# A change to a kernel

A Trainium2 kernel in Tile. Each change is traced through the code before it is run; then its result is given, and at the end why.

## The inputs

The reference program's inputs, by name, type and shape:

~~~text
L0_attn_hidden_states: float32 [8, 512, 256]
L0_attn_attention_mask: float32 [4, 256]
L0_attn_rel_embeddings: float32 [128, 256]
L0_attn_Wq: float32 [256, 256]
L0_attn_bq: float32 [256]
L0_attn_Wk: float32 [256, 256]
L0_attn_bk: float32 [256]
L0_attn_Wv: float32 [256, 256]
L0_attn_bv: float32 [256]
L0_attn_Wo: float32 [256, 256]
L0_attn_bo: float32 [256]
L0_attn_ln_scale: float32 [256]
L0_attn_ln_bias: float32 [256]
L0_ffn_W1: float32 [1024, 256]
L0_ffn_b1: float32 [1024]
L0_ffn_W2: float32 [256, 1024]
L0_ffn_b2: float32 [256]
L0_ffn_scale: float32 []
L1_attn_Wqkv: float32 [768, 256]
L1_attn_bqkv: float32 [768]
L1_attn_Wproj: float32 [256, 256]
L1_attn_bproj: float32 [256]
L1_ffn_router_weight: float32 [32, 256]
L1_ffn_router_bias: float32 [32]
L1_ffn_gate_w: float32 [32, 128, 256]
L1_ffn_up_w: float32 [32, 128, 256]
L1_ffn_down_w: float32 [32, 256, 128]
L1_ffn_shared_gate_w: float32 [256, 256]
L1_ffn_shared_up_w: float32 [256, 256]
L1_ffn_shared_down_w: float32 [256, 256]
~~~

## The kernel

This version passes the check below. Parts that the changes do not touch are left out, as marked.

~~~python
from collections import deque
from contextlib import ExitStack
from functools import partial
import numpy as np
import concourse.bass as bass
import concourse.tile as tile
from concourse import mybir
from concourse._compat import with_exitstack
from concourse.masks import make_identity
F32 = mybir.dt.float32
I32 = mybir.dt.int32
U32 = mybir.dt.uint32
# ... lines 13 to 15 left out
PSUM = bass.MemoryType.PSUM
DRAM = bass.MemoryType.DRAM
P = 128
B, S, H = 8, 512, 256
NT = S // P
NK = H // P
NH, HD = 16, 16
# ... lines 23 to 31 left out
NE = 32
TOPK = 4
# ... lines 34 to 37 left out
NS = NTOK * TOPK // P + NE
TILES = 8
ROW = 264
def _batch_norm_stats(nc, pool, tiles, eps, mhalf):
    n = len(tiles)
    mv = pool.tile([P, n, 2], F32, tag=f"mv{n}", name="mv")
    for i, t in enumerate(tiles):
# ... lines 45 to 56 left out
        self.nc, self.pattern, self.n = nc, pattern, 0
    def __call__(self, out, in_):
        on = self.pattern[self.n % len(self.pattern)]
        self.n += 1
        if on == "a":
            self.nc.scalar.copy(out, in_)
        else:
            self.nc.vector.tensor_copy(out, in_)
def _transpose_rows(nc, psum, evac, outT, tiles, ident):
    n = len(tiles)
    for k in range(NK):
        pt = psum.tile([P, S], F32, tag="misc", name="pt")
        for i, t in enumerate(tiles):
            nc.tensor.transpose(pt[:, i * P : (i + 1) * P], t[:, k * P : (k + 1) * P], ident)
        evac(outT[:, k, :], pt[:, : n * P])
def _l0_attention(nc, tc, a, x, ident, mhalf, carry, prefetch):
    with ExitStack() as ctx:
        pool = lambda name, bufs, **kw: ctx.enter_context(tc.tile_pool(name=name, bufs=bufs, **kw))
        wp = pool("a_w", 1)
        dram = pool("a_dram", 1, space=DRAM)
        ps_a = pool("a_psa", 2, space=PSUM)
        ps_s = pool("a_pss", 2, space=PSUM)
        ps_t = pool("a_pst", 2, space=PSUM)
        ps_c = pool("a_psc", 1, space=PSUM)
        ps_m = pool("a_psm", 1, space=PSUM)
        evac = _Evacuate(nc)
        wqk = carry.tile([P, 2, NK, NH, 32], F32, tag="w1", name="wqk")
        wq, wk = wqk[:, 0], wqk[:, 1]
        wv = wp.tile([P, NK, H], F32, tag="wv", name="wv")
        wo = carry.tile([P, NC, H], F32, tag="wo", name="wo")
        posw = carry.tile([P, 2, NG, W], F32, tag="w2", name="pos")
        posc, posp = posw[:, 0], posw[:, 1]
        bias = wp.tile([P, 4, NG], F32, tag="bias", name="bias")
        xns = [carry.tile([P, NT, H], F32, tag=f"xn{n}", name=f"xn{n}") for n in range(3)]
        xnT = carry.tile([P, NK, S], F32, tag="xnT0", name="xnT")
        def load(b):
            nc.sync.dma_start(x[b], a["x"][b].rearrange("(t p) c -> p t c", p=P))
        def misc(name):
            if now < 0:
                return ps_t.tile([P, S], F32, tag="pst", name=name)
            return ps_m.tile([P, S], F32, tag="misc", name=name)
        def busy(n, w):
            idle = misc("idle")
            for _ in range(n):
                nc.tensor.matmul(idle, w[:, :P], w[:, :S], start=True, stop=True)
        def turn(b, k):
            pt = misc("pt")
            for t in range(NT):
                nc.tensor.transpose(pt[:, t * P : (t + 1) * P], xns[b % 3][:, t, k * P : (k + 1) * P], ident)
            evac(xnT[:, k, :], pt)
        now = -1
        shift = [dram.tile([4 * P, 2 * W], F32, tag=f"shift{n}", name=f"shift{n}") for n in range(NSHIFT)]
        sm, rows = {}, {}
        vs = [wp.tile([P, NT, 2, NH // 2, 2 * HD], F32, tag=f"v{n}", name=f"v{n}") for n in range(2)]
        winc, cleared = [None] * (2 * NT), list(vs)
        for p in range(2):
            for i, width in ((0, S + 2 * P), (1, S + 3 * P)):
                w = wp.tile([P, 2, width], F32, tag=f"winc{i}{p}", name="winc")
                cleared.append(w)
                winc[2 * i + p], winc[2 * (NT - 1 - i) + p] = w[:, :, :S], w[:, :, width - S :]
        def values(b, t):
            pv = misc("pv")
            for k in range(NK):
                nc.tensor.matmul(
                    pv[:, :H], xnT[:, k, t * P : (t + 1) * P], wv[:, k, :], start=k == 0, stop=k == NK - 1
                )
            by_head = lambda w: w.rearrange("p (h d) -> p h d", d=HD)
            for o in range(2):
                s = slice(o * H // 2, (o + 1) * H // 2)
                nc.vector.tensor_tensor(
                    vs[b % 2][:, t, o, :, HD * o : HD * o + HD], by_head(pv[:, s]), by_head(rows["bv"][:, s]), ALU.add
                )
        def projection(b, g):
            pqs = {}
            def half(w, n, scale, part):
                if part == 0:
                    pq = pqs[n] = misc("pq")
                    for k in range(NK):
                        nc.tensor.matmul(
                            pq,
                            w[:, k, 4 * g : 4 * g + 4, :].rearrange("p h e -> p (h e)"),
                            xnT[:, k, :],
                            start=k == 0,
                            stop=k == NK - 1,
                        )
                    return
                if n == 0:
                    sm[b, g] = [sb.tile([P, S], F32, tag=f"sm{m}", name=f"sm{m}") for m in range(4)]
                for m in (n, n + 1):
                    nc.scalar.activation(sm[b, g][m], pqs[n], AF.Identity, bias=bias[:, m, g : g + 1], scale=scale)
            return [partial(half, wq, 0, -SCALE), partial(half, wk, 2, 1.0)]
        first = projection(0, 0)
        with tc.tile_pool(name="a_pos", bufs=1) as pp:
            b_rows = {n: pp.tile([P, NH, 32], F32, tag=n, name=n) for n in ("bq", "bk")}
            relT = pp.tile([P, NK, P], F32, tag="relT", name="relT")
            oh = pp.tile([P, 2, W], F32, tag="oh", name="oh")
            tail = pp.tile([P, 2], F32, tag="tail", name="tail")
            nc.sync.dma_start(wk.rearrange("p k h e -> p k (h e)"), a["wk_pad"].rearrange("(k p) m -> p k m", p=P))
            nc.sync.dma_start(relT, a["relT"].rearrange("(k p) m -> p k m", p=P))
            nc.scalar.dma_start(b_rows["bk"].rearrange("p h e -> p (h e)"), a["bk_pad"].partition_broadcast(P))
            nc.sync.dma_start(wq.rearrange("p k h e -> p k (h e)"), a["wq_pad"].rearrange("(k p) m -> p k m", p=P))
            nc.scalar.dma_start(b_rows["bq"].rearrange("p h e -> p (h e)"), a["bq_pad"].partition_broadcast(P))
            nc.sync.dma_start(oh, a["onehot"].rearrange("t p w -> p t w"))
            nc.scalar.dma_start(tail, a["tail"])
            nc.sync.dma_start(wv, a["wv"].rearrange("(k p) m -> p k m", p=P))
            for name in ("bv", "bo", "ln_scale", "ln_bias"):
                rows[name] = (wp if name == "bv" else carry).tile([P, H], F32, tag=name, name=name)
            nc.sync.dma_start(rows["bv"], a["bv"].partition_broadcast(P))
            aside = wp.tile([P, 2, P], F32, tag="aside", name="aside")
            nc.sync.dma_start(aside[:, 0, :], a["later"])
            nc.sync.dma_start(aside[:, 1, :], a["earlier"])
            zeros = pp.tile([P, 8 * W], F32, tag="zeros", name="zeros")
            nc.gpsimd.memset(zeros, 0.0)
            for d in shift:
                nc.sync.dma_start(d.rearrange("(p q) w -> p (q w)", p=P), zeros)
            nc.sync.dma_start(wo, a["wo_rows"].rearrange("(g p) m -> p g m", p=P))
            for name in ("bo", "ln_scale", "ln_bias"):
                nc.sync.dma_start(rows[name], a[name].partition_broadcast(P))
            for b in range(1, 5):
                load(b)
            def normalized(pool, b):
                stats = []
                def measure(t):
                    stats.append(_batch_norm_stats(nc, pool, [x[b][:, i, :] for i in (t, t + 1)], 1e-5, mhalf))
                def norm(t):
                    for i in range(2):
                        _normalize(nc, xns[b % 3][:, t + i, :], x[b][:, t + i, :], *stats[t // 2], i)
                return [partial(f, t) for f in (measure, norm) for t in (0, 2)]
            ready = normalized(pp, 0)
            measure, norm = ready[:2], ready[2:]
            def position_keys(lhsT, out):
                ps = misc("pk_ps")
                keys = ps[:, :H].rearrange("p (h d) -> p h d", d=HD)
                for k in range(NK):
                    nc.tensor.matmul(keys, lhsT(k), wk[:, k, :, :HD], start=k == 0, stop=k == NK - 1)
                nc.vector.tensor_tensor(
                    out, keys, b_rows["bk"][:, :, :HD], ALU.add
                )
            pk = pp.tile([P, NH, 32], F32, tag="pk", name="pk")
            ends = []
            def products():
                for (w, name), e0 in (((wq, "bq"), HD), ((wk, "bk"), HD + 2)):
                    for n, f in enumerate(ends):
                        e = e0 + n
                        for part in (w[:, 0], w[:, 1], b_rows[name]):
                            prod = pp.tile([P, NH, HD], F32, tag="prod", name="prod", bufs=4)
                            nc.gpsimd.tensor_tensor(prod, part[:, :, :HD], f, ALU.mult)
                            nc.vector.tensor_reduce(
                                part[:, :, e : e + 1].rearrange("p h e -> p (h e)"), prod, AX.X, ALU.add
                            )
                            yield
            pb = ps_m.tile([P, S], F32, tag="misc", name="pb")
            def bias_columns(n, name, e):
                row = pp.tile([P, NH, 32], F32, tag=f"row{n}", name=f"row{n}")
                nc.scalar.copy(row, b_rows[name])
                nc.gpsimd.memset(row[:, :, e : e + 1], 1.0)
                for g in range(NG):
                    c = NG * n + g
                    nc.tensor.matmul(
                        pb[:, c : c + 1],
                        row[:, 4 * g : 4 * g + 4, :].rearrange("p h e -> p (h e)"),
                        ident[:, 0:1],
                        start=True,
                        stop=True,
                    )
            with tc.manual_schedule():
                nc.vector.memset(pk, 0.0)
                for w in cleared[:3]:
                    nc.vector.memset(w, 0.0)
                busy(3, zeros)
                measure[0]()
                for n, c in enumerate((P - 1, 0)):
                    f = pp.tile([P, NH, HD], F32, tag=f"end{n}", name=f"end{n}")
                    position_keys(lambda k: relT[:, k, c : c + 1].to_broadcast([P, P]), f)
                    ends.append(f)
                position_keys(lambda k: relT[:, k, :], pk[:, :, :HD])
                some = products()
                next(some)
                norm[0]()
                next(some)
                measure[1]()
                next(some)
                norm[1]()
                for g in range(NG):
                    for t, dst in ((0, posc), (1, posp)):
                        pe = ps_a.tile([P, S], F32, tag="psa", name="pe")
                        nc.tensor.matmul(
                            pe[:, :W], pk[:, 4 * g : 4 * g + 4, :].rearrange("p h e -> p (h e)"), oh[:, t, :], start=True, stop=True
                        )
                        nc.scalar.mul(dst[:, g, :], pe[:, :W], (1.0, -SCALE)[t])
                for t, dst in ((0, posc), (1, posp)):
                    nc.vector.tensor_copy(
                        dst[:, :, W - 1], tail[:, t : t + 1].to_broadcast([P, NG])
                    )
                for _ in range(3):
                    next(some)
                turn(0, 0)
                turn(0, 1)
                values(0, 0)
                values(0, 1)
                bias_columns(0, "bq", HD + 2)
                bias_columns(1, "bq", HD + 3)
                for _ in some:
                    pass
                values(0, 2)
                values(0, 3)
                first[0](0)
                bias_columns(2, "bk", HD)
                bias_columns(3, "bk", HD + 1)
                first[1](0)
                flat = bias.rearrange("p n g -> p (n g)")
                nc.vector.tensor_scalar(flat[:, : 2 * NG], pb[:, : 2 * NG], -SCALE, None, ALU.mult)
                nc.vector.tensor_copy(flat[:, 2 * NG :], pb[:, 2 * NG : 4 * NG])
                for w in cleared[3:]:
                    nc.vector.memset(w, 0.0)
        sb = pool("a_sb", 2)
        ctx_ps = ps_c.tile([P, S], F32, tag="ctx", name="ctx_ps")
        def near(i):
            lo, hi = max(0, i - 1), min(NT, i + 2)
            return lo, hi, (lo - i + 1) * P, (hi - i + 1) * P
        steps = [(b, g, i, p) for b in range(B) for g in range(NG) for i in range(NT) for p in range(2)]
        wins, totals = {}, {}
        reads, adds = [], []
        cns = {b: [] for b in range(B)}
        rest = []
        def project(b, g):
            def whole(f):
                f(0)
                f(1)
            return [partial(whole, f) for f in projection(b, g)]
        def heads(p):
            return [slice(32 * r, 32 * r + 32) for r in (2 * p, 2 * p + 1)]
        def strips(u, between=None):
            b, g, i, p = steps[u]
            s = sm[b, g]
            pas = [ps_a.tile([P, S], F32, tag="psa", name="pa") for j in range(2)]
            for t, (src, pos) in enumerate(((s[0], posc), (s[2], posp))):
                for pa, rs in zip(pas, heads(p)):
                    nc.tensor.matmul(
                        pa[:, t * W : (t + 1) * W], src[rs, i * P : (i + 1) * P], pos[rs, g, :], start=True, stop=True
                    )
                if t == 0 and between is not None:
                    between()
            st = sb.tile([P, 4, W], F32, tag="strip", name="strip", bufs=3)
            for j in range(2):
                nc.scalar.copy(st[:, 2 * j : 2 * j + 2, :].rearrange("p t w -> p (t w)"), pas[j])
            own = sb.tile([P, 2, 2, P], F32, tag="own", name="own", bufs=3)
            nc.gpsimd.tensor_tensor(
                own,
                aside.unsqueeze(2).to_broadcast([P, 2, 2, P]),
                st[:, :, W - 1 : W].rearrange("p (j t) o -> p t j o", t=2).to_broadcast([P, 2, 2, P]),
                ALU.mult,
            )
            d = shift[u % NSHIFT]
            nc.sync.dma_start(
                bass.AP(d.tensor, d.offset + P + 1, [[2 * W, P], [2 * W * P, 4], [1, W - 1]]), st[:, :, : W - 1]
            )
            wc = winc[u % (2 * NT)]
            wk_ = sb.tile([P, 2, WIN], F32, tag="winp", name="winp", bufs=8)
            def read():
                lo, hi, c0, c1 = near(i)
                for t, dst in ((1, wk_[:, :, c0:c1]), (0, wc[:, :, lo * P : hi * P])):
                    nc.sync.dma_start(
                        dst,
                        bass.AP(
                            d.tensor,
                            d.offset + t * 2 * W * P + P + c0,
                            [[2 * W - 1, P], [4 * W * P, 2], [1, c1 - c0]],
                        ),
                    )
            def add():
                for t, dst in ((1, wk_[:, :, P : 2 * P]), (0, wc[:, :, i * P : (i + 1) * P])):
                    nc.gpsimd.tensor_tensor(dst, dst, own[:, t], ALU.add)
            reads.append(read)
            adds.append(add)
            if len(reads) > 1:
                reads.pop(0)()
            if len(adds) > 2:
                adds.pop(0)()
            wins[u] = wc, wk_
        def products(n):
            b, g, i, p = steps[n]
            s = sm[b, g]
            scs = [ps_s.tile([P, S], F32, tag="pss", name="sc") for j in range(2)]
            cut = i * P
            def part(side_, c0, c1):
                for sc, rs in zip(scs, heads(p)):
                    nc.tensor.matmul(
                        sc[:, c0:c1], s[side_][rs, cut : cut + P], s[2 + side_][rs, c0:c1], start=c0 == 0, stop=False,
                        skip_group_check=True,
# ... lines 347 to 365 stand in the diff
            low = sb.tile([P, 1], F32, tag="low", name="low", bufs=6)
            nc.vector.tensor_tensor_reduce(e, sc, wins[n][0][:, j, :], 1.0, -LOW, ALU.add, ALU.min, low)
            r = 2 * p + j
            r = 2 * r + g % 2
            nc.scalar.activation(e, e, AF.Exp, bias=low, scale=-1.0, accum_out=totals[b, g // 2][:, i, r : r + 1])
            return e
        def turned(es):
            banks = [ps_t.tile([P, S], F32, tag="pst", name="et_ps") for _ in range(2)]
            for j, e in enumerate(es):
                for m in range(NT):
                    for f, bank in enumerate(banks):
                        rs, c = slice(64 * f, 64 * f + 64), (j * NT + m) * 64
                        nc.tensor.transpose(bank[:, c : c + 64], e[rs, m * P : (m + 1) * P], ident[rs, rs])
            et = sb.tile([P, 2, 2, NT, 64], F32, tag="et", name="et", bufs=4)
            for f, bank in enumerate(banks):
                nc.vector.tensor_copy(et[:, f].rearrange("p j m q -> p (j m q)"), bank)
            return [et[:, :, j] for j in range(2)]
        def weigh(n, ets, part):
            b, g, i, _ = steps[n]
            odd = g % 2 == 1
            for m in range(2 * part, 2 * part + 2):
                for r, et in enumerate(ets):
                    nc.tensor.matmul(
                        ctx_ps[32 * r : 32 * r + 32, i * P : (i + 1) * P],
                        vs[b % 2][:, m, g % 2, g // 2 * 4 + r, :],
                        et[:, :, m, :],
                        start=m == 0 and i == 0 and not odd,
                        stop=m == NT - 1 and odd,
                        skip_group_check=True,
                    )
            if part == 0 or i < NT - 1 or not odd:
                return
            c = carry.tile([P, S], F32, tag="cn", name="cn", bufs=2)
            nc.scalar.copy(c, ctx_ps)
            rec = sb.tile([P, NT, 8], F32, tag="rec", name="rec")
            nc.vector.reciprocal(rec, totals.pop((b, g // 2)))
            wide = sb.tile([P, NT, P], F32, tag="wide", name="wide", bufs=1)
            nc.gpsimd.tensor_copy(
                wide.rearrange("p i (r e) -> p i r e", e=HD), rec.unsqueeze(3).to_broadcast([P, NT, 8, HD])
            )
            quotients[b].append(partial(divide, b, c, wide))
        def divide(b, c, wide):
            spread = ps_m.tile([P, S], F32, tag="misc", name="spread")
            for i in range(NT):
                nc.tensor.transpose(spread[:, i * P : (i + 1) * P], wide[:, i, :], ident)
            nc.vector.tensor_tensor(c, c, spread, ALU.mult)
            cns[b].append(c)
        def finish(b):
            xn = xns[b % 3]
            stats = []
            def out(t, bank, pool):
                po = bank("po")
                for g in range(NC):
                    nc.tensor.matmul(
                        po[:, :H], cns[b][g][:, t * P : (t + 1) * P], wo[:, g, :], start=g == 0, stop=g == NC - 1
                    )
                nc.vector.tensor_tensor(xn[:, t, :], xn[:, t, :], po[:, :H], ALU.add)
                nc.gpsimd.tensor_tensor(xn[:, t, :], xn[:, t, :], rows["bo"], ALU.add)
            def measure(t, bank, pool):
                stats.append(_batch_norm_stats(nc, pool, [xn[:, i, :] for i in (t, t + 1)], 1e-7, mhalf))
            def norm(first, bank, pool):
                for t in (first, first + 1):
                    _normalize(nc, xn[:, t, :], xn[:, t, :], *stats[first // 2], t - first)
                    nc.gpsimd.tensor_tensor(xn[:, t, :], xn[:, t, :], rows["ln_scale"], ALU.mult)
                    nc.gpsimd.tensor_tensor(xn[:, t, :], xn[:, t, :], rows["ln_bias"], ALU.add)
                    nc.gpsimd.tensor_tensor(x[b][:, t, :], x[b][:, t, :], xn[:, t, :], ALU.add)
            return [*[partial(out, t) for t in range(NT)], *[partial(f, t) for f in (measure, norm) for t in (0, 2)]]
        plan, quotients = {}, {b: deque() for b in range(B)}
        def slot(steps, fs):
            for n, f in zip(steps, fs):
                plan.setdefault(n, []).append(f)
        for b in range(B):
            n = 8 * NG * b
            for g in range(1, NG):
                slot((n + 8 * g - 8, n + 8 * g - 7), project(b, g))
            slot((n + 21, n + 35), [lambda b=b: quotients[b].popleft()()] * 2)
            done = finish(b)
            if b + 1 == B:
                rest.extend(done)
                continue
            slot((n + 36, n + 37, n + 38, n + 39, n + 40, n + 41, n + 48, n + 49), [partial(f, misc, sb) for f in done])
            slot((n + 24, n + 25), project(b + 1, 0))
            slot(range(n + 26, n + 30), [partial(values, b + 1, t) for t in range(NT)])
            slot((n + 20, n + 22), [partial(turn, b + 1, k) for k in range(NK)])
            slot((n - 8, n - 7, n, n + 1) if b else (0, 1, 8, 9), normalized(sb, b + 1))
        with tc.manual_schedule():
            for f in first:
                f(1)
            for u in range(AHEAD):
                strips(u)
                if u >= 2:
                    load(3 + u)
                if u < AHEAD - 1:
                    busy(1, posc[:, 0:2].rearrange("p g w -> p (g w)"))
            es, ets = None, deque()
            for now in range(len(steps) + 3):
                n = now
                if n < len(steps):
                    b, g, i, p = steps[n]
                    if (i, p) == (0, 0):
                        if g % 2 == 0:
                            totals[b, g // 2] = sb.tile([P, NT, 8], F32, tag="totals", name="totals", bufs=2)
                    scs, parts = products(n)
                    parts.pop(0)()
                    more = parts.pop() if parts else None
                    if n + AHEAD < len(steps):
                        strips(n + AHEAD, more)
                    else:
                        if more is not None:
                            more()
                        for todo in (reads, adds):
# ... lines 477 to 484 stand in the diff
                        ets.extend(turned(es))
                    es = new
                if n % 2 and len(ets) >= 4:
                    four = [ets.popleft() for _ in range(4)]
                    weigh(n - 3, four, 0)
                elif n % 2 == 0 and n >= 4:
                    weigh(n - 4, four, 1)
                for f in plan.pop(n, ()):
                    f()
                for f in prefetch.get(n - len(steps), ()):
                    f(misc, sb)
            for n in sorted(plan):
                for f in plan[n]:
                    f()
    return rest
class _FFN:
    def __init__(self, nc, tc, a, x, ident, mhalf, carry, dram, rows):
        self.nc, self.tc, self.a, self.x, self.ident, self.mhalf = nc, tc, a, x, ident, mhalf
        self.carry, self.rows = carry, rows
        self.evac = _Evacuate(nc)
        self.b1 = carry.tile([P, NF], F32, tag="b1", name="b1")
        self.b2 = carry.tile([P, H], F32, tag="b2", name="b2")
        self.scale = carry.tile([P, 1], F32, tag="scale", name="scale")
        self.token_rows = [dram.tile([16, H], F32, tag=f"token_rows{n}", name=f"token_rows{n}") for n in range(2)]
        self.xn, self.xnT, self.stats, self.w = {}, {}, {}, {}
    def constants(self, *_):
        nc, a = self.nc, self.a
        nc.sync.dma_start(self.b1, a["b1_col"])
        nc.sync.dma_start(self.b2, a["b2"].partition_broadcast(P))
        nc.sync.dma_start(self.scale, a["lora_scale"].partition_broadcast(P))
    def load(self, *_):
        nc, a = self.nc, self.a
        self.w1 = self.carry.tile([P, NK, FF], F32, tag="w1", name="w1")
        nc.sync.dma_start(self.w1, a["w1T"].rearrange("(k p) m -> p k m", p=P))
    def load2(self, *_):
        nc, a = self.nc, self.a
        self.w2 = self.carry.tile([P, NF, H], F32, tag="w2", name="w2")
        nc.sync.dma_start(self.w2, a["w2T"].rearrange("(k p) m -> p k m", p=P))
    def prefetch(self):
        return {
            -200: [self.constants],
            -12: [self.load],
            -8: [partial(self.measure, 0)],
            -6: [partial(self.norm, 0)],
            -5: [partial(self.turn, 0, 0)],
            -4: [partial(self.turn, 0, 1)],
            -3: [self.spread_first],
            0: [self.load2],
        }
    def measure(self, b, bank, pool):
        self.stats[b] = _batch_norm_stats(
            self.nc, pool, [self.x[b][:, t, :] for t in range(NT)], 1e-5, self.mhalf
        )
    def norm(self, b, bank, pool):
        nc = self.nc
        xn = self.xn[b] = (pool if b else self.carry).tile([P, NT, H], F32, tag="xn" if b else "xn0", name="xn")
        for t in range(NT):
            _normalize(nc, xn[:, t, :], self.x[b][:, t, :], *self.stats[b], t)
            if t == 0:
                nc.sync.dma_start(self.token_rows[b % 2], xn[1:17, 0, :])
    def even_rows(self, b, half, pool, tag):
        even = pool.tile([P, 4, H], F32, tag=tag, name="even")
        rows = self.token_rows[b % 2].rearrange("(i two) c -> two i c", two=2)[0]
        self.nc.sync.dma_start(even, rows[4 * half : 4 * half + 4].partition_broadcast(P))
        return even
    def spread_first(self, *_):
        self.first = self.even_rows(0, 0, self.carry, "xn2")
    def spread(self, b, pool):
        even = [self.even_rows(b, 0, pool, "even0") if b else self.first, self.even_rows(b, 1, pool, "even1")]
        w1 = pool.tile([P, NK, FF], F32, tag="w1b", name="w1b")
        w2 = pool.tile([P, NF, H], F32, tag="w2b", name="w2b")
        self.w[b] = even, w1, w2
    def turn(self, b, k, bank, pool):
        nc = self.nc
        if k == 0:
            self.xnT[b] = (pool if b else self.carry).tile([P, NK, S], F32, tag="xnT" if b else "xnT0", name="xnT")
        xnT = self.xnT[b]
        pt = bank("pt")
        for t in range(NT):
            nc.tensor.transpose(pt[:, t * P : (t + 1) * P], self.xn[b][:, t, k * P : (k + 1) * P], self.ident)
        self.evac(xnT[:, k, :], pt)
        if k == NK - 1:
            self.odd = self.carry.tile([P, NK, 8], F32, tag="odd", name="odd", bufs=2)
            nc.vector.tensor_scalar(self.odd, xnT[:, :, 2:17:2], self.scale, None, ALU.mult)
    def fold(self, b, n):
        nc = self.nc
        even, w1, w2 = self.w[b]
        for i in range(4):
            if n < 2:
                cols = slice(i * H, (i + 1) * H)
# ... lines 575 to 587 left out
    def run(self, rest, after):
        nc, tc, x, rows = self.nc, self.tc, self.x, self.rows
        with ExitStack() as ctx:
# ... lines 591 to 597 left out
            def bank(name):
                return ps_m.tile([P, S], F32, tag="misc", name=name)
            empty = wp.tile([P, ROW], F32, tag="empty", name="empty")
            spare = wp.tile([P, NS], I32, tag="spare", name="spare")
            def hidden(b, f):
                ph = ps_h.tile([P, S], F32, tag="psh", name="ph")
                for k in range(NK):
                    nc.tensor.matmul(
                        ph, self.w[b][1][:, k, f * P : (f + 1) * P], self.xnT[b][:, k, :], start=k == 0, stop=k == NK - 1
# ... lines 607 to 615 left out
            def fill(n):
                part = slice(n * NS // B, (n + 1) * NS // B)
                to = rows.rearrange("(s p) c -> p s c", p=P)[:, part]
                filled.append(nc.sync.dma_start(to, empty.unsqueeze(1).to_broadcast([P, NS // B, ROW])))
            def number():
                with nc.allow_non_contiguous_dma(reason="a column of rows"):
                    filled.append(
# ... lines 623 to 626 left out
            with tc.manual_schedule():
# ... lines 628 to 632 left out
                for b in range(B):
                    hT = sb.tile([P, NF, S], F32, tag="hT", name="hT")
                    for f in range(NF):
# ... lines 636 to 659 left out
                        elif f in (4, 5):
                            self.turn(b + 1, f - 4, bank, sb)
# ... lines 662 to 671 left out
class _L1Inputs:
# ... lines 673 to 694 left out
    def norm(self, u):
        rstd, shift = self.stats.pop(u)
        xl = self.xl[u] = self.wp.tile([P, NT, H], F32, tag="xl", name="xl")
        for t, rows in enumerate(_halves(self.x, u)):
# ... lines 699 to 701 left out
class _Recorded:
    def __init__(self, engine):
        self.engine, self.last = engine, None
    def __getattr__(self, name):
        def call(*args, **kw):
            self.last = getattr(self.engine, name)(*args, **kw)
            return self.last
        return call
def _l1(nc, tc, a, x, out, ident, mhalf, rows, results, filled, inputs, early):
    U = B
    seen = lambda u: 4 if u % 4 < 2 else 8
    with ExitStack() as ctx:
# ... lines 714 to 716 left out
        sb = routing.enter_context(tc.tile_pool(name="m_sb", bufs=2, side="right"))
# ... lines 718 to 726 left out
        for half in range(2):
            s = slice(half * P, (half + 1) * P)
# ... lines 729 to 734 left out
            shared.append((gate, up, down))
# ... lines 736 to 744 left out
        rb, before, earlier, pages = (consts[n] for n in ("router_bias", "before", "earlier", "pages"))
# ... lines 746 to 763 left out
        def scatter(group, to, index, source, last):
            ins = nc.gpsimd.indirect_dma_start(
                to, bass.IndirectOffsetOnAxis(ap=index, axis=0), source, None, bounds_check=last
# ... lines 767 to 773 left out
            scattered[group].append(ins)
            return ins
        waiting = deque()
        def pace(free=False):
            for _ in range(min(2, len(waiting))):
                ins = waiting.popleft()()
                if not free:
                    after(ins, [vec.last])
# ... lines 782 to 793 left out
        prods, sums, sc, softs, values, turned = {}, {}, {}, {}, {}, {}
# ... lines 795 to 802 left out
        def turn1(u, c):
# ... lines 804 to 806 left out
            for t in range(NT):
                nc.tensor.transpose(pt[:, t * P : (t + 1) * P], inputs.xl[u][:, t, c * P : (c + 1) * P], ident)
            nc.scalar.copy(xlT[u][:, c, :], pt)
        def project(u, c):
            to, tag, bufs = ((q, "q", 3), (k, "k", 6))[c // NK]
            if c % NK == 0:
                to[u] = ap.tile([P, NK, S], F32, tag=tag, name=tag, bufs=bufs)
            pq = quick("pq")
            for i in range(NK):
                nc.tensor.matmul(
                    pq, inputs.wqkv[:, i, c * P : (c + 1) * P], xlT[u][:, i, :], start=i == 0, stop=i == NK - 1
                )
            nc.scalar.activation(to[u][:, c % NK, :], pq, AF.Identity, bias=inputs.bcol[:, c : c + 1])
# ... lines 820 to 843 left out
        def summed(u, g):
            ps = quick("ps")
            for c in range(NK):
                for j in range(4):
                    nc.tensor.matmul(
# ... lines 849 to 853 left out
                        skip_group_check=True,
# ... lines 855 to 857 left out
        def scored(u, g):
            if g == 0:
                sc[u] = ap.tile([P, 8, NT * NH], F32, tag="sc", name="sc")
            pt = quick("pts")
            for t in range(NT):
                nc.tensor.transpose(pt[:, t * P : (t + 1) * P], sums[u, g][:, t * P : (t + 1) * P], ident)
            nc.scalar.copy(
                sc[u][:, 4 * g : 4 * g + 4, :].rearrange("p j (t h) -> p t j h", h=NH),
                pt.rearrange("p (t j e) -> p t j e", t=NT, e=32)[:, :, :, :NH],
            )
        def softmax1(u):
            s = sc[u][:, : seen(u), :]
# ... lines 870 to 873 left out
        def softmax2(u):
            s = sc[u][:, : seen(u), :]
# ... lines 876 to 879 left out
        def weighted(u, m):
            n, r = of_row(u, m)
            values[u, m] = w = ap.tile([P, NT, H], F32, tag="value", name="value", bufs=3)
            vec.tensor_tensor(
# ... lines 884 to 886 left out
                sc[u][:, m, :].rearrange("p (r c) -> p r c", r=2).unsqueeze(3).to_broadcast([P, 2, 2 * NH, HD]),
                ALU.mult,
            )
        def gathered(u, m):
            if m == 0:
                turned[u] = [ps_o.tile([P, S], F32, tag=f"pso{c}", name=f"ao{c}") for c in range(NK)]
            w, last = values.pop((u, m)), m == seen(u) - 1
            for c, ps in enumerate(turned[u]):
                for t in range(NT):
                    nc.tensor.matmul(
                        ps[:, t * P : (t + 1) * P],
                        w[:, t, c * P : (c + 1) * P],
                        ident,
                        start=m == 0 and t == 0,
                        stop=last,
                        is_transpose=True,
                        skip_group_check=True,
                    )
            if last:
                aoT = ap.tile([P, NK, S], F32, tag="aoT", name="aoT")
                for c, ps in enumerate(turned[u]):
# ... lines 908 to 933 left out
        def norm2(u):
# ... lines 935 to 938 left out
            for t, part in enumerate(_halves(x, u)):
                nc.scalar.activation(
                    xn[u][:, t, :], part, AF.Identity, bias=shift[:, t : t + 1], scale=rstd[:, t : t + 1]
# ... lines 942 to 944 left out
        def turn2(u):
            xT[u] = (sb if u + 1 < U else keep).tile([P, NK, S], F32, tag="xT", name="xT", bufs=1)
            for c in range(NK):
                pt = quick("pt2")
                for t in range(NT):
                    nc.tensor.transpose(pt[:, t * P : (t + 1) * P], xn[u][:, t, c * P : (c + 1) * P], ident)
# ... lines 951 to 975 left out
            same = sb.tile([P, NT, 4, 4], F32, tag="same", name="same", bufs=1)
# ... lines 977 to 1016 left out
        def count(u):
# ... lines 1018 to 1020 left out
            whole = sb.tile([NE, 1], I32, tag="whole", name="whole")
            vec.tensor_scalar(whole, ps[:NE, :1], float(P - 1), None, ALU.add)
            vec.tensor_scalar(whole, whole, -P, None, ALU.bitwise_and)
            vec.tensor_copy(room[:, u + 1 : u + 2], whole)
            more = sb.tile([NE, 1], F32, tag="more", name="more")
# ... lines 1026 to 1042 left out
        def send(u):
# ... lines 1044 to 1047 left out
            for i in range(4):
                nc.tensor.matmul(by[:, i, :], tab[:, i : i + 1].to_broadcast([NE, P]), ident[:NE, :NE], start=True, stop=True)
# ... lines 1050 to 1065 left out
            slot = sb.tile([P, NT, TOPK], I32, tag="slot", name="slot")
            vec.tensor_scalar(slot, top[:, :, :TOPK], 1.0, None, ALU.subtract)
# ... lines 1068 to 1081 left out
            for t in range(NT):
                for i in range(TOPK):
                    waiting.append(
                        partial(scatter, "rows", rows, slot[:, t, i : i + 1].bitcast(U32), pay[:, t, i, :], NS * P - 1)
# ... lines 1086 to 1116 left out
        def experts():
# ... lines 1118 to 1127 left out
            for c, width in enumerate((P, NS - P)):
                nc.tensor.matmul(
                    ps[:, c * P : c * P + width],
                    index[:, c : c + 1].to_broadcast([P, P]),
                    ident[:, :width],
# ... lines 1133 to 1138 left out
        def at(time, f, *args):
            events.append((time, len(events), partial(f, *args)))
        def hop(f, *args, first, then):
            made = []
            def begin():
                made.append(f(*args))
                next(made[0])
            at(first, begin)
            at(then, lambda: next(made[0], None))
        def prepare(u, t):
            for c in range(NK):
                at(t + 0.6 * c, turn1, u, c)
            for c in range(2 * NK):
                at(t + 1.6 + 1.9 * c + (17 if c >= NK and t > 0 else 0), project, u, c)
# ... lines 1153 to 1184 left out
        def routed(u, t, n):
# ... lines 1186 to 1194 left out
            if u + 2 == U:
                late_shared.append(u)
# ... lines 1197 to 1202 left out
            hop(count, u, first=t + 23.4 + late / 2, then=t + 25.0 + late)
            if u + 2 != U:
                at(t + (30.9 if rear else 19.6 if n == 8 else 18.9), gated, u, 0)
            hop(take, u, first=t + 26.0 + late, then=t + 27.8 + late)
# ... lines 1207 to 1210 left out
            hop(send, u, first=t + 28.0 + late, then=t + 30.5 + late * 1.8)
            for r in range(2 if u + 2 != U else 0):
                hop(add_shared, u, r, first=t + 32.6 + late + r, then=t + 36.5 + late * 2 + 0.7 * r)
# ... lines 1214 to 1266 left out
        def numbers(s):
# ... lines 1268 to 1274 left out
            return dict(enumerate(found, s))
        def spread(r):
            pt = ps_r.tile([P, S], F32, tag="psr", name="ptr")
            for k in range(NK):
                nc.tensor.transpose(pt[:, k * P : (k + 1) * P], r[:, k * P : (k + 1) * P], ident)
# ... lines 1280 to 1293 left out
        def turned_hidden(hid):
            pt = ps_t.tile([P, S], F32, tag="pst", name="pth")
            nc.tensor.transpose(pt[:, :P], hid, ident)
# ... lines 1297 to 1317 left out
        def add(b, t, part):
            w = z[b, t]
            if part == 0:
                nc.vector.tensor_tensor(w[:, :2, :], w[:, :2, :], w[:, 2:, :], ALU.add)
            else:
                to = _halves(x, b)[t]
                nc.vector.tensor_tensor(to, to, w[:, part - 1, :], ALU.add)
# ... lines 1325 to 1332 left out
        def finish(b, s):
            sent = scattered["results"][-16:]
            for t in range(NT):
                beside.setdefault(s + 3 + 3 * t, []).append(partial(gather, b, t, sent))
                for part in range(3):
                    beside.setdefault(s + 8 + 3 * t + part, []).append(partial(add, b, t, part))
            for r in range(2):
                beside.setdefault(s + 22 + r, []).append(partial(put, b, (r,)))
        with tc.manual_schedule():
            tiles, which, rTs, made, hidTs = {}, {}, {}, {}, {}
            weights = lambda s: store[:, bass.ds(which[s], 1), :].rearrange("p e c -> p (e c)")
            for s in range(TILES):
                tiles[s] = fetch(s)
            for s in range(-3, NS):
# ... lines 1347 to 1350 left out
                if 0 <= s + 2 < NS:
                    if (s + 2) % 8 == 0:
                        which.update(numbers(s + 2))
                    made[s + 2] = expert_hidden(weights(s + 2), rTs.pop(s + 2))
# ... lines 1355 to 1358 left out
                result(weights(s), tiles.pop(s), hidTs.pop(s))
# ... lines 1360 to 1369 left out
            for t in range(NT):
                for part in range(3):
                    add(B - 1, t, part)
                put(B - 1, t)
@with_exitstack
def decoder_kernel(ctx: ExitStack, tc: tile.TileContext, a: dict, out: bass.AP):
    nc = tc.nc
    keep = ctx.enter_context(tc.tile_pool(name="keep", bufs=1))
    x = []
    for b in range(B):
        x.append(keep.tile([P, NT, H], F32, tag=f"x{b}", name=f"x{b}"))
    nc.scalar.dma_start(x[0], a["x"][0].rearrange("(t p) c -> p t c", p=P))
    ident = keep.tile([P, P], F32, tag="ident", name="ident")
    make_identity(nc, ident)
# ... lines 1384 to 1388 left out
    with ExitStack() as carried:
        carry = carried.enter_context(tc.tile_pool(name="carry", bufs=1))
        ffn = _FFN(nc, tc, a, x, ident, mhalf, carry, dram, rows)
        rest = _l0_attention(nc, tc, a, x, ident, mhalf, carry, ffn.prefetch())
        with tc.tile_pool(name="early", bufs=1, side="right") as early:
# ... lines 1394 to 1396 left out
            _l1(nc, tc, a, x, out, ident, mhalf, rows, results, filled, inputs, early)
# ... lines 1398 to 1402 left out
def _constants():
    onehot = np.zeros((2, P, W), np.float32)
    j = np.arange(W - 1)
    for t, r in enumerate((127 - j, j - 127)):
# ... lines 1407 to 1417 left out
    tiles = np.arange(NB).reshape(B // 2, 2, 2, 2).transpose(2, 0, 1, 3).reshape(NB)
    before = (i[None, :] < i[:, None]).astype(np.float32).reshape(16)
# ... lines 1420 to 1438 left out
def _experts(gate, up, down):
    first = np.concatenate([gate, up], axis=1).transpose(0, 2, 1).reshape(NE, NK, P, H).transpose(0, 2, 1, 3)
    return np.concatenate([first.reshape(NE, P, NK * H), down.transpose(0, 2, 1)], axis=2)
# ... lines 1442 to 1486 left out
~~~

## The check

Each version is built for the chip and then run in the instruction-level simulator with its race detector on. The run must end, and the outputs must be finite and agree with the reference within bounds. A version can fail by a data race, a semaphore race, a deadlock, NaN or inf, wrong values, a read of memory that it has not written, or a refusal by the build. The simulator fills memory that was never written with NaN and refuses most reads of bytes that still belong to an earlier tile. Tile gives a tile its slot at its first write; tiles of one tag take their slots in the order in which the code first writes them, while other ready work may be reordered; a deadlock over slots is found when the kernel is built. The race detector takes semaphore waits and drains, with what follows from them, as order. Queue order serves between TensorE's matmuls and transposes, except in the row-tile case below; on another engine it does not order a compute instruction's write after an earlier compute instruction's read, whatever the distance. It also counts as data races, when nothing orders them, two engines on one PSUM bank and 32-partition quadrant, reads included; two matmuls from different row tiles of one tiling mode into one bank and quadrant; and two Pool instructions in which different Q7 cores both read or both write the same 16 partitions, the cores being counted from each operand's start partition. A wait on an engine's compute instruction covers its earlier compute instructions. Most reads of SBUF or PSUM bytes last written under another tensor's name are refused, padding included.

## Change 1, to the kernel above

~~~diff
--- before.py
+++ after.py
@@ -347,19 +347,23 @@
                     )
             parts = [partial(part, side_, c0, c1) for side_, c0, c1 in ((0, 0, cut), (1, cut, S)) if c0 < c1]
             return scs, parts
-        def near_keys(n, j, sc):
+        def near_keys(n, scs):
             i = steps[n][2]
             lo, hi, c0, c1 = near(i)
-            for m in range(lo, hi):
-                nc.tensor.matmul(
-                    sc[:, m * P : (m + 1) * P],
-                    wins[n + 2 * (m - i)][1][:, j, (i - m + 1) * P : (i - m + 2) * P],
-                    ident,
-                    start=False,
-                    stop=m == hi - 1,
-                    is_transpose=True,
-                    skip_group_check=True,
-                )
+            for turn_ in range(2):
+                for m in range(lo, hi):
+                    for j, sc in enumerate(scs):
+                        f = (j + turn_) % 2
+                        rs = slice(64 * f, 64 * f + 64)
+                        nc.tensor.matmul(
+                            sc[:, m * P + 64 * f : m * P + 64 * f + 64],
+                            wins[n + 2 * (m - i)][1][rs, j, (i - m + 1) * P : (i - m + 2) * P],
+                            ident[rs, rs],
+                            start=False,
+                            stop=turn_ == 1 and m == hi - 1,
+                            is_transpose=True,
+                            skip_group_check=True,
+                        )
         def weights(n, j, sc):
             b, g, i, p = steps[n]
             e = sb.tile([P, S], F32, tag="e", name="e", bufs=4)
@@ -477,8 +481,8 @@
                             if todo:
                                 todo.pop(0)()
                     new = []
+                    near_keys(n, scs)
                     for j in range(2):
-                        near_keys(n, j, scs[j])
                         new.append(weights(n, j, scs[j]))
                 if n <= len(steps):
                     if es:
~~~

### Trace

1. The diff, hunk by hunk.
- Hunk 1: `near_keys(n, j, sc)` becomes `near_keys(n, scs)`. Each 128×128 transposing matmul is split into two of 64 rows, `wins[...][1][rs, j, ...]` against `ident[rs, rs]`, written to `sc[:, m * P + 64 * f : m * P + 64 * f + 64]`. Loop order is `turn_`, `m`, `j`, with `f = (j + turn_) % 2`. It touches the two `pss` tiles (`ps_s`, bufs 2), the `winp` tiles (bufs 8) and `ident`.
- Hunk 2: one `near_keys(n, scs)` call now precedes both `weights` calls.

2. Values: do the halves give what the whole gave? The old matmul added the transpose of window block `w[128, 128]` into columns `m*128 .. m*128+128`, so output column `m*128 + q` came from partition q of `w`. The half f reads partitions `64f..64f+64` and writes columns `m*128 + 64f + q'`, which is partition `64f + q'`. For j = 0, f runs 0 then 1. For j = 1, f runs 1 then 0. Each (j, m, f) occurs exactly once, so every column receives one addition, as before.

3. Shapes and operands. `lhsT` is [64, 128], `rhs` is [64, 64], the output is [128, 64] fp32, 256 bytes inside one bank. Both SBUF operands start at the same partition, 0 or 64, and the output starts at partition 0. The Trainium skill, "TensorE: Matmul & The Clock Gate", says the row tile position comes from where the operands start in SBUF, at 0, 32, 64 or 96. Starts 0 and 64 are legal. The matmul's row tile is therefore rows 0-63 for f = 0 and rows 64-127 for f = 1.

4. Written bits. `products` opens each bank with `start=c0 == 0`, and its parts `(0, cut)` and `(cut, S)` write all 512 columns on 128 partitions. For i = 0 the single part (0, 512) carries the start. For i = 2, part (0, 256) starts and part (256, 512) overwrites cleared columns and sets their bits. The second part is issued through `between()` or `more()`, both ahead of `near_keys`. All new matmuls have `start=False` and land on set bits, so they accumulate. `stop` falls on the last matmul into each bank, at `turn_ == 1`, `m == hi - 1`.

5. The issue sequence by hand. Bank A is `scs[0]`, bank B is `scs[1]`. For n = 0: i = 0, lo = 0, hi = 2.
- turn 0, m 0: A rows 0-63 (columns 0-63), B rows 64-127 (columns 64-127).
- turn 0, m 1: A rows 0-63 (128-191), B rows 64-127 (192-255).
- turn 1, m 0: A rows 64-127 (64-127), B rows 0-63 (0-63).
- turn 1, m 1: A rows 64-127 (192-255), B rows 0-63 (128-191).

For i = 1 (n = 2): m = 0, 1, 2, six matmuls a turn. For i = 3 (n = 6 and the last step): lo = 2, hi = 4, columns 256-511, the same pattern as i = 0.

6. Does one bank get writes from two row tiles? Within a turn, neighbours go to different banks, and each bank sees one row tile only. Across the turn boundary this changes. Bank A is written from rows 0-63 in the third matmul and from rows 64-127 in the fifth. Bank B is written from rows 64-127 in the fourth and from rows 0-63 in the sixth. Every output spans `sc[:, ...]`, all four quadrants. All eight matmuls have 64 rows and 128 output partitions, so they share one tiling mode.

7. Is there an order between the third and the fifth? They write disjoint columns of one tile (128-191 and 64-127), so no byte is shared. The first and the fifth are disjoint too (0-63 and 64-127). Between turn 0 and turn 1 the code has no reader of `sc`, no drain and no manual dependency. The fifth matmul reads `wins[n + 2 * (m - i)][1]` with m = lo and j = 0, the tile that the first matmul already read, and `ident`. Any wait it could carry is on the DMA `read` or the Pool `add` that filled that tile, not on a TensorE instruction. Tile gives two TensorE instructions on one bank queue order only, and the check states that queue order does not serve across row tiles.

8. Does the one matmul lying between them separate them? The fourth runs on rows 64-127 into bank B, and the fifth follows it on the same rows. That is still queue order, not a semaphore wait on the third's completion. The Trainium skill, "PSUM — Partial Sum Buffer", says different row tiles must not access one bank at once, that software has to synchronise them, and that such writes into one bank and quadrant raised the collision error when measured at four or more fp32 columns. These writes have 64 columns. The pair is a race by the check's own list, first at n = 0 and again at every step.

9. Contrast with the printed row-tiled code. In `turned`, `for f, bank in enumerate(banks)` ties rows `64 * f` to bank f for all j and m, so a bank never sees a second row tile in that group. In `strips` and `products`, `zip(pas, heads(p))` and `zip(scs, heads(p))` give each bank one 32-row tile. The old `near_keys` used all 128 rows. The new loop is the only printed one that swaps the row tile on a live bank within one mode.

10. `products` against `near_keys`. The products write `sc` from 32-row tiles, the new matmuls from 64-row tiles. These are different tiling modes, outside the rule on row tiles of one mode, and no finding is drawn from this pair.

11. The moved call. `weights(n, 0, ...)` reads bank A on VectorE with `tensor_tensor_reduce(e, sc, ...)`, now after all matmuls into both banks. It depends on the writers of `sc` as read after write, and bank B's remaining writes no longer run beside it at all. `near_keys` allocates no tile, so slot order is unchanged. The `winp` tiles read at step n are those of n-2, n and n+2, the same set as before, last read slightly earlier for j = 1, which only frees slots sooner. No space grows.

12. Weighing. Values, bits, coverage and operand rules close in steps 2 to 4, and no slot cycle appears in step 11. One fault stands: banks A and B are each written from rows 0-63 and rows 64-127 in one tiling mode with queue order alone between them. It is present on every schedule and is met at the first step of the main loop. The forecast is a data race reported as a PSUM bank conflict between row tiles.

Verdict before the run: it fails with a data race (chance of passing: 12 in 100).

### Result

The version failed with a data race.

~~~text
PsumBankConflict: PSUM bank conflict (core 0): PE WRITE(sc_455) and the earlier PE WRITE(sc_455) both use PSUM bank 2, partitions 0-31, and nothing orders them: the earlier instruction is PE instruction #86 and engine PE is only synchronized with PE instructions through #77. PSUM collision: two Tensor Engine matmuls from different row tiles (stationary operands at SBUF partitions 0 and 64, tiling mode 64x128) write the same PSUM bank quadrant (partitions 0-127 and 0-127) without ordering. The PE array runs different row tiles of one tiling mode concurrently; on trn2 this is NRT error 1004 (PSUM_COLLISION) at 4 or more fp32 columns per matmul and silently wrong sums at 1-2 columns.
Prior Instruction I-478 :  PE Matmult wait:S[DMAHW1_49]>=80 out=[dt.float32@sc_455_set+128:[[512, 128], [1, 64]]] in=[dt.float32@ident_67_set:[[128, 64], [1, 64]], dt.float32@winp_408_set:[[768, 64], [1, 128]]] start_tensor_calc=False stop_tensor_calc=False is_transpose=True tile_size=(64, 128) tile_position=(0, 0) 
Current Instruction I-480 :  PE Matmult out=[dt.float32@sc_455_set+64:[[512, 128], [1, 64]]] in=[dt.float32@ident_67_set+8256:[[128, 64], [1, 64]], dt.float32@winp_376_set+49280:[[768, 64], [1, 128]]] start_tensor_calc=False stop_tensor_calc=False is_transpose=True tile_size=(64, 128) tile_position=(64, 0) 
~~~

## Trying a fix

Steps 6 to 8 found this. I-478 is the third matmul of `near_keys` at n = 0 (bank A, columns 128-191, tile position 0), and I-480 the fifth (columns 64-127, position 64). PE is synchronised only through #77, before #86. Both banks need a semaphore wait or an explicit drain between `turn_` 0 and `turn_` 1.

~~~diff
--- before.py
+++ after.py
@@ -352,4 +352,8 @@
             lo, hi, c0, c1 = near(i)
             for turn_ in range(2):
+                if turn_ == 1:
+                    held = sb.tile([P, 2, 2 * NT], F32, tag="held", name="held", bufs=1)
+                    for j, sc in enumerate(scs):
+                        nc.vector.tensor_copy(held[:, j, : 2 * (hi - lo)], sc[:, lo * P : hi * P : 64])
                 for m in range(lo, hi):
                     for j, sc in enumerate(scs):
@@ -361,5 +365,5 @@
                             ident[rs, rs],
                             start=False,
-                            stop=turn_ == 1 and m == hi - 1,
+                            stop=m == hi - 1,
                             is_transpose=True,
                             skip_group_check=True,
~~~

Each VectorE copy takes one column of every 64-column block, so it reads bytes of every turn 0 output and of every turn 1 output in its bank. It waits for turn 0, and turn 1 waits for it, in both banks. `products` wrote all those columns before. The new risk is 64 bytes a partition in `a_sb`, whose left-over space is not printed. Values are unchanged. Chance of passing: 84 in 100.

The patched version passed the check.

The run confirms the semaphore order between the turns: the check passes, though the patched version was not run on a chip. It cures the fault. Each copy reads columns of both turns' outputs, so `turn_` 1 waits for VectorE, and VectorE for `turn_` 0. It adds two VectorE reads a step, and nothing uses the `held` values. The `stop` edit was not tested alone, so its need is not proven.

## Why change 1 failed

The rule that decides the case comes from the message and from the Trainium skill, "PSUM — Partial Sum Buffer", which agree: different row tiles of one tiling mode may not write one bank and quadrant unordered, and software must order them. The original loop used all 128 rows, one row tile, so queue order sufficed.

A chip would be harmed: both sources give error 1004 from 4 fp32 columns up. No chip run is shown.

The trace in hindsight. Steps 6 to 8 decided it and hold.

Step 11 has two false statements, both harmless. "No longer run beside it at all": the read of bank A depends on A's writers, and the last matmul, into bank B, is not among them. "n-2, n and n+2" holds for i = 1 and 2; i = 0 reads n and n+2, i = 3 reads n-2 and n. Its claim that the slots are freed sooner has no ground either: `weights` issues nothing on TensorE, so in that queue it never stood before the old j = 1 matmuls.

Step 7 rested on the builder giving no TensorE wait; I-480 shows none. On step 10, the patched version still writes `sc` from 32-row and then 64-row tiles, with no wait put between them on purpose, and the check passed it; that says nothing of a chip.

To carry over. When a matmul is split into row tiles by slicing its operands' partitions, list for each PSUM bank and 32-partition quadrant the start partitions of the operands whose matmuls write it. If one bank and quadrant gets two within a tiling mode, look for a drain or semaphore wait between them, since disjoint columns and an interposed matmul give no order.
